# A change to a kernel

A Trainium2 kernel in Tile. Each change is traced through the code before it is run; then its result is given, and at the end why.

## The kernel

This version passes the check below.

~~~python
from contextlib import ExitStack
from itertools import zip_longest
import numpy as np
import concourse.bass as bass
import concourse.tile as tile
from concourse import mybir
from concourse.bass import ts
from concourse.masks import make_identity
from concourse._compat import with_exitstack
F32 = mybir.dt.float32
I32 = mybir.dt.int32
U16 = mybir.dt.uint16
AF = mybir.ActivationFunctionType
ALU = mybir.AluOpType
AX = mybir.AxisListType
P = 128
PATCH, STRIDE = 16, 8
NF = PATCH // 2 + 1
EPS = 1e-5
TERMS = [
    list(range(0, NF, 2)) + [NF + f for f in range(2, NF - 1, 2)],
    list(range(1, NF, 2)) + [NF + f for f in range(1, NF - 1, 2)],
]
CH = len(TERMS[0]) // 2
BQ, BK, BV, DEC, G1, B1, G2, B2, MB1, EB1 = 0, 2, 4, 6, 8, 10, 12, 14, 16, 24
@with_exitstack
def vit_tower_kernel(
    ctx: ExitStack,
    tc: tile.TileContext,
    x: bass.AP,
    coef: bass.AP,
    wtok: bass.AP,
    wqkv: bass.AP,
    vecs: bass.AP,
    w1: bass.AP,
    w2: bass.AP,
    mb2: bass.AP,
    rw: bass.AP,
    wex: bass.AP,
    route_c: bass.AP,
    out: bass.AP,
):
    nc = tc.nc
    B, NBLK, _, XW = x.shape
    D = wtok.shape[2]
    C = P // 2
    H = w1.shape[1]
    E = rw.shape[1]
    KD, KH = D // P, H // P
    J = STRIDE // 2
    TT = 4
    BLK = TT * P
    U = TT // 2
    NV = 8
    NQ = XW // (J * NV) // TT
    S = 2 * P
    NW = wex.shape[1]
    NB = B * NBLK
    NTOK = NB * BLK
    RW = D + 4
    FIRST, DIFF, SECOND, NUMBER = D, D + 1, D + 2, D + 3
    NS = NB - 1
    PERB = 2 * BLK // S
    FULL = [max(0, PERB * n - (E - 1)) for n in range(NS)]
    FULL.append(PERB * NS + E - 1)
    REG = NTOK + S
    SPARE = E - 1
    ROWS = E * REG + SPARE * S
    KMAX = FULL[NS] - FULL[NS - 1]
    const = ctx.enter_context(tc.tile_pool(name="const", bufs=1))
    early = ExitStack()
    emb = early.enter_context(tc.tile_pool(name="emb", bufs=1, side="right"))
    xpool = early.enter_context(tc.tile_pool(name="xp", bufs=1, side="right"))
    p_mm = ctx.enter_context(tc.tile_pool(name="p_mm", bufs=4, space=bass.MemoryType.PSUM))
    p_tm = ctx.enter_context(tc.tile_pool(name="p_tm", bufs=3, space=bass.MemoryType.PSUM))
    p_sm = ctx.enter_context(tc.tile_pool(name="p_sm", bufs=1, space=bass.MemoryType.PSUM))
    ident = const.tile([P, P], F32)
    make_identity(nc, ident)
    def load_x(i):
        xb = xpool.tile([P, XW], F32, name="xb")
        nc.sync.dma_start(out=xb, in_=x[i // NBLK, i % NBLK])
        return xb
    wu = emb.tile([P, 5, J, D], F32)
    with tc.tile_pool(name="prep", bufs=1) as prep:
        cf = prep.tile([P, J, 2 * CH * 2], F32)
        nc.sync.dma_start(out=cf, in_=coef)
        wf = prep.tile([P, 2, CH, D], F32)
        for odd in range(2):
            nc.sync.dma_start(out=wf[:, odd], in_=wtok[:, odd * CH : (odd + 1) * CH, :])
        xs = {0: load_x(0)}
        same = prep.tile([P, C], F32)
        nc.vector.tensor_tensor(same, ident[:, :C], ident[:, C:], ALU.add)
        shape = [P, 2 * CH * 2, C]
        mix = prep.tile([P, J, 2 * CH * 2, C], F32)
        for j in range(J):
            nc.vector.tensor_tensor(
                mix[:, j],
                cf[:, j, :].unsqueeze(2).to_broadcast(shape),
                same.unsqueeze(1).to_broadcast(shape),
                ALU.mult,
            )
        for j in range(J):
            ps = p_mm.tile([P, 2, D], F32, name="mm")
            for odd in range(2):
                for k in range(CH):
                    n = (odd * CH + k) * 2
                    nc.tensor.matmul(
                        ps[:, odd, :],
                        lhsT=mix[:, j, n : n + 2, :].rearrange("p h c -> p (h c)"),
                        rhs=wf[:, odd, k, :],
                        start=k == 0,
                        stop=k == CH - 1,
                    )
            nc.scalar.copy(wu[:, 1:3, j, :], ps)
            E_j, O_j = wu[:, 1, j, :], wu[:, 2, j, :]
            nc.vector.scalar_tensor_tensor(wu[:, 3, j, :], E_j, 3.0, O_j, ALU.mult, ALU.subtract)
            nc.vector.tensor_tensor(wu[:, 0, j, :], E_j, O_j, ALU.add)
            nc.vector.tensor_tensor(wu[:, 4, j, :], E_j, O_j, ALU.subtract)
    vec = const.tile([P, vecs.shape[1]], F32)
    nc.sync.dma_start(out=vec, in_=vecs)
    wqkv_sb = const.tile([P, 3, KD, D], F32)
    nc.sync.dma_start(out=wqkv_sb, in_=wqkv.rearrange("w (k p) d -> p w k d", p=P))
    w1_sb = const.tile([P, KD, H], F32)
    nc.sync.dma_start(out=w1_sb, in_=w1.rearrange("(k p) h -> p k h", p=P))
    w2_sb = const.tile([P, KH, D], F32)
    nc.sync.dma_start(out=w2_sb, in_=w2.rearrange("(k p) d -> p k d", p=P))
    rw_sb = const.tile([P, KD, E], F32)
    nc.sync.dma_start(out=rw_sb, in_=rw.rearrange("(k p) e -> p k e", p=P))
    mb2_sb = const.tile([P, D], F32)
    nc.sync.dma_start(out=mb2_sb, in_=mb2.partition_broadcast(P))
    rc = const.tile([P, 2, P], F32)
    nc.sync.dma_start(out=rc, in_=route_c)
    mhalf = const.tile([P, 2, TT], F32)
    nc.gpsimd.memset(mhalf, -0.5)
    key0 = const.tile([P, TT, E], F32)
    for e in range(E):
        nc.gpsimd.memset(key0[:, :, e : e + 1], float(E - e))
    tile_f = const.tile([1, KMAX], F32)
    nc.gpsimd.iota(tile_f, pattern=[[1, KMAX]], base=0, channel_multiplier=0, allow_small_or_imprecise_dtypes=True)
    ones_e = const.tile([1, E], F32)
    nc.gpsimd.memset(ones_e, 1.0)
    euler = const.tile([P, TT], F32)
    nc.gpsimd.memset(euler, float(np.e))
    first = const.tile([P, E + 1], F32)
    for e in range(E + 1):
        nc.gpsimd.memset(first[:, e : e + 1], float(e * REG))
    cnt = const.tile([P, E], F32)
    nc.gpsimd.tensor_copy(cnt, first[:, :E])
    taken = const.tile([1, E], F32)
    nc.gpsimd.memset(taken, 0.0)
    none = const.tile([P, 2, RW], F32)
    nc.gpsimd.memset(none, 0.0)
    nc.gpsimd.iota(
        none[:, :, NUMBER : NUMBER + 1].bitcast(I32), pattern=[[1, 2]], base=NTOK, channel_multiplier=2
    )
    dram = ctx.enter_context(tc.tile_pool(name="dram", bufs=1, space=bass.MemoryType.DRAM))
    one = ctx.enter_context(tc.tile_pool(name="one", bufs=1))
    two = ctx.enter_context(tc.tile_pool(name="two", bufs=2))
    three = ctx.enter_context(tc.tile_pool(name="three", bufs=3))
    four = ctx.enter_context(tc.tile_pool(name="four", bufs=4))
    six = ctx.enter_context(tc.tile_pool(name="six", bufs=6))
    five = ctx.enter_context(tc.tile_pool(name="five", bufs=5))
    twelve = ctx.enter_context(tc.tile_pool(name="twelve", bufs=12))
    small = ctx.enter_context(tc.tile_pool(name="small", bufs=2))
    def fold(w, g, b, to):
        n, M = w.shape[1], w.shape[3] // P
        ps = p_sm.tile([P, n * M], F32, name="sm")
        for i in range(n):
            for m in range(M):
                for k in range(KD):
                    nc.tensor.matmul(
                        ps[:, i * M + m : i * M + m + 1],
                        lhsT=w[:, i, k, ts(m, P)],
                        rhs=vec[:, b + k : b + k + 1],
                        start=k == 0,
                        stop=k == KD - 1,
                    )
        nc.vector.tensor_tensor(vec[:, to : to + n * M], vec[:, to : to + n * M], ps, ALU.add)
        for k in range(KD):
            nc.scalar.mul(w[:, :, k, :], w[:, :, k, :], vec[:, g + k : g + k + 1])
    class Norm:
        def __init__(self):
            self.st = small.tile([P, TT, 6], F32, name="st")
            self.mv = small.tile([P, TT, 2], F32, name="mv")
        def stats(self, src, t):
            nc.vector.bn_stats(self.st[:, t, :], src[:, t, :])
            nc.vector.bn_aggr(self.mv[:, t, :], self.st[:, t, :])
        def factors_here(self):
            self.rstd = small.tile([P, 1, TT], F32, name="rstd1")
            y, var, t = self.rstd[:, 0, :], self.mv[:, :, 1], self.st[:, :, 0]
            bits = y.bitcast(I32)
            nc.vector.tensor_scalar(var, var, EPS, None, ALU.add)
            nc.vector.tensor_scalar(bits, var.bitcast(I32), 1, None, ALU.arith_shift_right)
            nc.vector.tensor_scalar(bits, bits, -1.0, float(0x5F375A00), ALU.mult, ALU.add)
            for _ in range(3):
                nc.vector.tensor_tensor(t, y, y, ALU.mult)
                nc.vector.scalar_tensor_tensor(t, t, -0.5, var, ALU.mult, ALU.mult)
                nc.vector.scalar_tensor_tensor(y, t, 1.5, y, ALU.add, ALU.mult)
        def factors(self, twice=False):
            n = 2 if twice else 1
            self.rstd = small.tile([P, n, TT], F32, name=f"rstd{n}")
            nc.gpsimd.tensor_scalar(self.rstd[:, 0, :], self.mv[:, :, 1], EPS, None, ALU.add)
            if twice:
                nc.gpsimd.tensor_scalar(
                    self.rstd[:, 1, :], self.mv[:, :, 1], 1.0 + EPS, EPS * EPS, ALU.mult, ALU.add
                )
            nc.gpsimd.tensor_tensor(self.rstd, self.rstd, mhalf[:, 0:n, :], ALU.pow)
        def apply(self, dst, src, i=0):
            for t in range(TT):
                nc.vector.tensor_scalar(
                    dst[:, t, :D],
                    src[:, t, :],
                    self.mv[:, t, 0:1],
                    self.rstd[:, i, t : t + 1],
                    ALU.subtract,
                    ALU.mult,
                )
    def to_features(dst, src):
        for k in range(KD):
            ps = p_mm.tile([P, BLK], F32, name="mm")
            for t in range(TT):
                nc.tensor.transpose(ps[:, ts(t, P)], src[:, t, ts(k, P)], ident)
            nc.scalar.copy(dst[:, k, :], ps)
    def halves(a):
        return [a.bitcast(U16)[:, :, i : 2 * D : 2] for i in (1, 0)]
    class Turn:
        def split(self, src):
            planes = one.tile([P, TT, 2 * D], U16, name="planes")
            for i, half in enumerate(halves(src)):
                nc.scalar.copy(planes[:, :, i * D : (i + 1) * D], half)
            self.start([planes.rearrange("p t d -> p (t d)")])
        def start(self, planes):
            self.turned = one.tile([P, TT, 2, KD, P], U16, name="turned")
            n = TT // len(planes)
            for j, plane in enumerate(planes):
                to = self.turned[:, j * n : (j + 1) * n]
                nc.sync.dma_start(out=to.rearrange("p t i k q -> p (t i k) q"), in_=plane, transpose=True)
        def join(self, dst, copy):
            for k in range(KD):
                to = dst[:, k, :].bitcast(U16).rearrange("p (t q i) -> p i t q", t=TT, i=2)
                for i in range(2):
                    copy(to[:, 1 - i], self.turned[:, :, i, k, :])
    def feature_mm(w, rhs, m):
        ps = p_mm.tile([P, BLK], F32, name="mm")
        for k in range(KD):
            nc.tensor.matmul(ps, lhsT=w[:, k, ts(m, P)], rhs=rhs[:, k, :], start=k == 0, stop=k == KD - 1)
        return ps
    def rows_of(i):
        return out[ts(i, BLK), :].rearrange("(q t) d -> q t d", q=P)
    carry = const.tile([P, KD], F32)
    EARLY = 6
    class Block:
        def __init__(self, i):
            self.i = i
        def differences(self, xb):
            w = J * NV
            s0 = xb[:, : w * (NQ + 1)].rearrange("p (w n) -> p w n", n=NQ + 1)
            s1, s2, s3 = [
                xb[:, w * (NQ * r + 1) : w * (NQ * (r + 1) + 1)].rearrange("p (w n) -> p w n", n=NQ)
                for r in range(1, TT)
            ]
            self.xv = emb.tile([P, 5, w, NQ], F32, name="xv")
            v = [self.xv[:, i] for i in range(5)]
            def more(to, a, by, b):
                nc.vector.scalar_tensor_tensor(to, a, by, b, ALU.mult, ALU.add)
            def less(to, a, b):
                nc.vector.tensor_tensor(to, a, b, ALU.subtract)
            less(v[1], s3, s2)
            less(v[2], s2, s1)
            more(v[2], v[2], -2.0, v[1])
            more(v[1], s1, -2.0, v[1])
            less(v[3], s3, s1)
            less(v[0], s0[:, :, :NQ], s2)
            more(v[0], v[0], 2.0, v[3])
            less(v[4], s0[:, :, 1:], s2)
            more(v[4], v[3], -2.0, v[4])
        def embed(self):
            xv = self.xv.rearrange("p i (j w) n -> p i j (w n)", j=J)
            self.h = three.tile([P, TT, D], F32, name="h")
            h = [self.h[:, t, :] for t in range(TT)]
            def products(which):
                ps = p_tm.tile([P, 2, D], F32, name="tm")
                for n, i in enumerate(which):
                    for j in range(J):
                        nc.tensor.matmul(
                            ps[:, n, :], lhsT=xv[:, i, j, :], rhs=wu[:, i, j, :], start=j == 0, stop=j == J - 1
                        )
                return ps
            def scaled(to, a, by, b, op):
                nc.vector.scalar_tensor_tensor(to, a, by, b, ALU.mult, op)
            ab = emb.tile([P, 2, D], F32, name="ab")
            nc.scalar.copy(ab, products((1, 2)))
            a, b = ab[:, 0, :], ab[:, 1, :]
            p, q = h[0], h[3]
            scaled(p, b, 1.0 / 3, a, ALU.add)
            scaled(q, b, -1.0 / 3, a, ALU.add)
            yield
            ps = products((3, 0))
            c, m0 = ps[:, 0, :], ps[:, 1, :]
            norm = Norm()
            scaled(h[2], c, 2.0 / 3, p, ALU.subtract)
            scaled(h[1], c, 1.0 / 3, q, ALU.subtract)
            scaled(h[0], m0, 0.5, p, ALU.subtract)
            scaled(h[0], c, 1.0 / 6, h[0], ALU.add)
            scaled(h[3], c, 4.0 / 3, q, ALU.subtract)
            for t in range(TT - 1):
                norm.stats(self.h, t)
            yield
            nc.vector.tensor_tensor(h[3], products((4,))[:, 0, :], h[3], ALU.add)
            norm.stats(self.h, TT - 1)
            norm.factors(twice=True)
            yield
            self.z = one.tile([P, TT, D], F32, name="z")
            self.zz = one.tile([P, TT, D], F32, name="zz")
            norm.apply(self.zz, self.h, 1)
            norm.apply(self.z, self.h, 0)
        def split1(self):
            if self.i < EARLY:
                return
            self.turn = Turn()
            self.turn.split(self.zz)
        def features1(self):
            self.hT = two.tile([P, KD, BLK], F32, name="hT")
            if self.i < EARLY or self.i == NS:
                to_features(self.hT, self.zz)
                return
            self.turn.join(self.hT, nc.vector.tensor_copy)
        def retention(self, m):
            if m == 0:
                self.kv = one.tile([P, KD, BLK], F32, name="kv")
                self.ret = one.tile([P, KD, BLK], F32, name="ret")
            ks = two.tile([P, BLK], F32, name="ks")
            at = slice(m, m + 1)
            def tiles_order(a):
                return a.rearrange("p (r w) -> p w r", r=TT)
            def own_order(a):
                return a.rearrange("p (w r) -> p w r", r=TT)
            pk = feature_mm(wqkv_sb[:, 1], self.hT, m)
            nc.scalar.activation(own_order(ks), tiles_order(pk), AF.Identity, bias=vec[:, BK + m : BK + m + 1])
            pv = feature_mm(wqkv_sb[:, 2], self.hT, m)
            nc.vector.scalar_tensor_tensor(
                own_order(self.kv[:, m, :]),
                tiles_order(pv),
                vec[:, BV + m : BV + m + 1],
                own_order(ks),
                ALU.add,
                ALU.mult,
            )
            nc.vector.tensor_tensor_scan(
                ks,
                vec[:, DEC + m : DEC + m + 1].to_broadcast([P, BLK]),
                self.kv[:, m, :],
                0.0 if self.i % NBLK == 0 else carry[:, at],
                ALU.mult,
                ALU.add,
            )
            nc.vector.tensor_copy(carry[:, at], ks[:, BLK - 1 : BLK])
            pq = feature_mm(wqkv_sb[:, 0], self.hT, m)
            nc.vector.scalar_tensor_tensor(
                tiles_order(self.ret[:, m, :]),
                tiles_order(pq),
                vec[:, BQ + m : BQ + m + 1],
                own_order(ks),
                ALU.add,
                ALU.mult,
            )
        def residual(self):
            norm = Norm()
            for u in range(U):
                ps = p_tm.tile([P, 2, D], F32, name="tm")
                for i in range(2):
                    for k in range(KD):
                        nc.tensor.transpose(
                            ps[:, i, ts(k, P)], self.ret[:, k, ts(2 * u + i, P)], ident
                        )
                nc.vector.tensor_tensor(self.z[:, ts(u, 2), :], ps, self.z[:, ts(u, 2), :], ALU.add)
                for i in range(2):
                    norm.stats(self.z, 2 * u + i)
            norm.factors_here()
            self.zz = one.tile([P, TT, D], F32, name="zz")
            norm.apply(self.zz, self.z)
        def sum_up(self):
            nc.vector.tensor_tensor(self.h, self.h, self.z, ALU.add)
            nc.vector.tensor_tensor(self.h, self.h, mb2_sb.unsqueeze(1).to_broadcast([P, TT, D]), ALU.add)
        def split2(self):
            if self.i < EARLY:
                return
            self.turn = Turn()
            self.turn.split(self.zz)
        def features2(self):
            self.hT = two.tile([P, KD, BLK], F32, name="hT")
            if self.i < EARLY or self.i == NS:
                to_features(self.hT, self.zz)
                return
            self.turn.join(self.hT, nc.scalar.copy)
        def mlp_in(self, m):
            if m == 0:
                self.aT = one.tile([P, KH, BLK], F32, name="aT")
            ps = feature_mm(w1_sb, self.hT, m)
            nc.scalar.activation(self.aT[:, m, :], ps, AF.Relu, bias=vec[:, MB1 + m : MB1 + m + 1])
        def mlp_out(self, u, between=None):
            if u == 0:
                self.norm = Norm()
            ps = p_tm.tile([P, 2, D], F32, name="tm")
            for i in range(2):
                if i and between:
                    between()
                for k in range(KH):
                    nc.tensor.matmul(
                        ps[:, i, :],
                        lhsT=self.aT[:, k, ts(u * 2 + i, P)],
                        rhs=w2_sb[:, k, :],
                        start=k == 0,
                        stop=k == KH - 1,
                    )
            nc.vector.tensor_tensor(self.h[:, ts(u, 2), :], ps, self.h[:, ts(u, 2), :], ALU.add)
            for i in range(2):
                self.norm.stats(self.h, u * 2 + i)
            if u == U - 1:
                self.norm.factors_here() if self.i >= NS - 1 else self.norm.factors()
                self.tok = one.tile([P, TT, D], F32, name="tok")
                self.norm.apply(self.tok, self.h)
                if self.i == NS:
                    nc.vector.tensor_tensor(self.h, self.h, self.tok, ALU.add)
                    return
                mean, rstd = self.norm.mv[:, :, 0], self.norm.rstd[:, 0, :]
                self.by = small.tile([P, 2, TT], F32, name="by")
                nc.vector.tensor_scalar(self.by[:, 0, :], rstd, 1.0, None, ALU.add)
                nc.vector.scalar_tensor_tensor(self.by[:, 1, :], mean, -1.0, rstd, ALU.mult, ALU.mult)
        def store(self):
            by = self.by
            for t in range(TT):
                nc.scalar.activation(
                    self.h[:, t, :],
                    self.h[:, t, :],
                    AF.Identity,
                    bias=by[:, 1, t : t + 1],
                    scale=by[:, 0, t : t + 1],
                )
            self.stored = nc.sync.dma_start(out=rows_of(self.i), in_=self.h)
            unordered("sums", self.stored, ())
        def rows(self):
            self.row = two.tile([P, TT, RW], I32, name="row")
            for i, half in enumerate(halves(self.tok)):
                nc.scalar.copy(self.row.bitcast(U16)[:, :, i * D : (i + 1) * D], half)
            nc.gpsimd.iota(
                self.row[:, :, NUMBER : NUMBER + 1],
                pattern=[[1, TT]],
                base=self.i * BLK,
                channel_multiplier=TT,
            )
        def turn3(self):
            self.turn = Turn()
            self.turn.start([self.row.bitcast(U16)[:, t, : 2 * D] for t in range(TT)])
        def join3(self):
            self.tokT = one.tile([P, KD, BLK], F32, name="tokT")
            self.turn.join(self.tokT, nc.vector.tensor_copy)
        def features3(self):
            self.tokT = one.tile([P, KD, BLK], F32, name="tokT")
            to_features(self.tokT, self.tok)
        def logits(self, t):
            if t == 0:
                self.lg = p_sm.tile([P, TT, E], F32, name="sm")
            for k in range(KD):
                nc.tensor.matmul(
                    self.lg[:, t, :],
                    lhsT=self.tokT[:, k, ts(t, P)],
                    rhs=rw_sb[:, k, :],
                    start=k == 0,
                    stop=k == KD - 1,
                )
        def choose(self):
            ps = self.lg
            shape = [P, TT, E]
            def wide(a):
                return a.unsqueeze(2).to_broadcast(shape)
            lg = small.tile(shape, F32, name="lg")
            top = small.tile([P, TT], F32, name="top")
            if self.i == NS:
                first_key = small.tile([P, TT], F32, name="first_key")
            else:
                first_key = self.row.bitcast(F32)[:, :, FIRST]
            nc.vector.tensor_copy(lg, ps)
            nc.vector.tensor_reduce(top, lg, AX.X, ALU.max)
            nc.vector.tensor_tensor(lg, lg, wide(top), ALU.subtract)
            key = small.tile(shape, F32, name="key")
            self.oh = oh = small.tile([P, 2, TT, E], F32, name="oh")
            nc.vector.scalar_tensor_tensor(key, lg, 0.0, key0, ALU.is_equal, ALU.mult)
            nc.vector.tensor_reduce(first_key, key, AX.X, ALU.max)
            nc.vector.tensor_tensor(oh[:, 0], key, wide(first_key), ALU.is_equal)
            nc.vector.scalar_tensor_tensor(lg, oh[:, 0], -3.0e38, lg, ALU.mult, ALU.add)
            second = small.tile([P, TT], F32, name="second")
            nc.vector.tensor_reduce(second, lg, AX.X, ALU.max)
            nc.vector.tensor_tensor(key, lg, wide(second), ALU.is_equal)
            nc.vector.tensor_tensor(key, key, key0, ALU.mult)
            nc.vector.tensor_reduce(top, key, AX.X, ALU.max)
            nc.vector.tensor_tensor(oh[:, 1], key, wide(top), ALU.is_equal)
            self.both = small.tile(shape, F32, name="both")
            nc.vector.tensor_tensor(self.both, oh[:, 0], oh[:, 1], ALU.add)
            self.ex = small.tile([P, TT], F32, name="ex")
            nc.gpsimd.tensor_tensor(self.ex, euler, second, ALU.pow)
        def weights(self, diff, second):
            share = small.tile([P, TT], F32, name="share")
            nc.vector.tensor_scalar(share, self.ex, 1.0, None, ALU.add)
            nc.vector.reciprocal(share, share)
            nc.vector.tensor_tensor(second, share, self.ex, ALU.mult)
            nc.vector.tensor_tensor(diff, share, second, ALU.subtract)
        def combine(self):
            diff = small.tile([P, TT], F32, name="diff")
            second = small.tile([P, TT], F32, name="second")
            self.weights(diff, second)
            shape = [P, TT, E]
            self.share = self.both
            nc.vector.tensor_tensor(self.share, self.both, second.unsqueeze(2).to_broadcast(shape), ALU.mult)
            first = self.oh[:, 0]
            nc.vector.tensor_tensor(first, first, diff.unsqueeze(2).to_broadcast(shape), ALU.mult)
            nc.vector.tensor_tensor(self.share, self.share, first, ALU.add)
        def place(self):
            oh = self.oh
            ps = p_sm.tile([P, 2, TT, E], F32, name="sm")
            for i in range(2):
                nc.tensor.matmul(ps[:, i], lhsT=rc[:, i, :], rhs=self.both, start=True, stop=True)
            before = small.tile([P, TT, E], F32, name="before")
            nc.vector.tensor_copy(before[:, 0, :], cnt)
            for t in range(TT):
                upto = cnt if t == TT - 1 else before[:, t + 1, :]
                nc.vector.tensor_tensor(upto, ps[:, 1, t, :], before[:, t, :], ALU.add)
            nc.vector.tensor_tensor(before, ps[:, 0], before, ALU.add)
            nc.vector.tensor_tensor(oh, oh, before.unsqueeze(1).to_broadcast([P, 2, TT, E]), ALU.mult)
            to = small.tile([P, 2, TT], I32, name="to")
            rowf = small.tile([P, 2, TT], F32, name="rowf")
            nc.vector.tensor_reduce(rowf, oh, AX.X, ALU.add)
            nc.vector.tensor_copy(to, rowf)
            self.weights(self.row.bitcast(F32)[:, :, DIFF], self.row.bitcast(F32)[:, :, SECOND])
            writes = []
            for t in range(TT):
                for c in range(2):
                    write = nc.gpsimd.indirect_dma_start(
                        out=xbuf,
                        out_offset=bass.IndirectOffsetOnAxis(ap=to[:, c, t : t + 1], axis=0),
                        in_=self.row[:, t, :],
                        in_offset=None,
                    )
                    unordered("rows", write, ())
                    writes.append(write)
            if self.i == 0:
                spare = xbuf[E * REG :, :].rearrange("(i p c) d -> p i (c d)", i=SPARE, p=P)
                zeros = none.rearrange("p c d -> p (c d)").unsqueeze(1).to_broadcast([P, SPARE, 2 * RW])
                write = nc.sync.dma_start(out=spare, in_=zeros.bitcast(I32))
                unordered("rows", write, ())
                writes.append(write)
                write = nc.sync.dma_start(
                    out=out[NTOK:, :].rearrange("(p c) d -> p c d", p=P), in_=none[:, :, :D]
                )
                unordered("sums", write, ())
            return writes
        def pads(self, writes):
            ends = small.tile([1, E], I32, name="ends")
            nc.vector.tensor_copy(ends, cnt[0:1, :])
            for e in range(E):
                end = nc.sync.value_load(ends[:, e : e + 1], min_val=e * REG, max_val=e * REG + NTOK)
                pad = xbuf[bass.ds(end, S), :].rearrange("(p c) d -> p c d", p=P)
                write = nc.sync.dma_start(out=pad, in_=none.bitcast(I32))
                unordered("rows", write, ())
                writes.append(write)
    def after(what, others):
        for other in others:
            tc.add_manual_dep(
                what.ins,
                other.ins.name,
                mybir.DependencyInfo(mybir.DependencyClass.Sync, mybir.DependencyReason.DATA),
                reason="rows",
            )
    def unordered(name, what, others):
        tc.declare_no_dep(what.ins, group=name, keep=[o.ins for o in others], reason="rows of their own")
        after(what, others)
        tc.add_to_no_dep_group(name, what.ins)
    xbuf = dram.tile([ROWS, RW], I32, name="xbuf")
    def take(n, block, writes):
        k = FULL[n] - FULL[n - 1]
        if not k:
            return
        full = small.tile([1, E], F32, name="full")
        nc.vector.tensor_tensor(full, cnt[0:1, :], first[0:1, :E], ALU.subtract)
        if n == NS:
            nc.vector.tensor_scalar(full, full, float(S - 1), None, ALU.add)
        whole = small.tile([1, E], I32, name="whole")
        nc.vector.tensor_copy(whole, full)
        nc.vector.tensor_scalar(whole, whole, S.bit_length() - 1, None, ALU.arith_shift_right)
        nc.vector.tensor_copy(full, whole)
        nc.vector.tensor_tensor(full, full, taken, ALU.subtract)
        upto = small.tile([1, E + 1], F32, name="upto")
        nc.vector.memset(upto[:, 0:1], 0.0)
        nc.vector.tensor_tensor_scan(upto[:, 1:], ones_e, full, 0.0, ALU.mult, ALU.add)
        base = small.tile([1, E + 1], F32, name="base")
        nc.vector.tensor_tensor(base[:, :E], taken, upto[:, :E], ALU.subtract)
        nc.vector.tensor_scalar(base[:, E:], upto[:, E:], -1.0, None, ALU.mult)
        nc.vector.scalar_tensor_tensor(base, base, float(S), first[0:1, :], ALU.mult, ALU.add)
        step = small.tile([1, E], F32, name="step")
        nc.vector.tensor_tensor(step, base[:, 1:], base[:, :E], ALU.subtract)
        shape = [1, k, E]
        past = small.tile([1, KMAX, E], F32, name="past")[:, :k, :]
        nc.vector.tensor_tensor(
            past,
            tile_f[:, :k].unsqueeze(2).to_broadcast(shape),
            upto[:, 1:].unsqueeze(1).to_broadcast(shape),
            ALU.is_ge,
        )
        table_f = small.tile([1, 2, KMAX], F32, name="table_f")[:, :, :k]
        nc.vector.tensor_reduce(table_f[:, 0, :], past, AX.X, ALU.add)
        nc.vector.tensor_tensor(past, past, step.unsqueeze(1).to_broadcast(shape), ALU.mult)
        nc.vector.tensor_reduce(table_f[:, 1, :], past, AX.X, ALU.add)
        nc.vector.scalar_tensor_tensor(
            table_f[:, 1, :], tile_f[:, :k], float(S), table_f[:, 1, :], ALU.mult, ALU.add
        )
        table = four.tile([1, 3, KMAX], I32, name="table")[:, :, :k]
        nc.vector.tensor_scalar(table[:, 0, :], table_f[:, 0, :], float(P), float((E - 1) * P), ALU.mult, ALU.min)
        nc.vector.tensor_scalar(table[:, 1, :], table_f[:, 1, :], base[:, 0:1], None, ALU.add)
        if block.i >= NS - 1:
            nc.vector.tensor_scalar(table[:, 2, :], table_f[:, 0, :], float(E - 1), None, ALU.min)
        if n < NS:
            nc.vector.tensor_scalar(upto, upto, float(k), None, ALU.min)
            nc.vector.tensor_tensor(taken, taken, upto[:, 1:], ALU.add)
            nc.vector.tensor_tensor(taken, taken, upto[:, :E], ALU.subtract)
        for t in range(k):
            tiles.append(Tile(table, t, block, writes if t == 0 else []))
    bank, loaded = [], []
    def load_bank():
        early.close()
        late = ctx.enter_context(tc.tile_pool(name="late", bufs=1, side="right"))
        bank.append(late.tile([P, E, NW], F32, name="bank"))
        for e in range(E):
            nc.scalar.dma_start(out=bank[0][:, e, :], in_=wex[ts(e, P), :])
            loaded.append(e)
            yield
    AHEAD = 4
    tiles = []
    added = []
    class Tile:
        def __init__(self, table, t, block, writes):
            self.table, self.t, self.block, self.writes = table, t, block, writes
        def load(self):
            t = self.t
            self.w = five.tile([P, NW], F32, name="w")
            if self.block.i < NS - 1:
                wrow = nc.sync.value_load(self.table[:, 0, t : t + 1], min_val=0, max_val=(E - 1) * P)
                nc.sync.dma_start(out=self.w, in_=wex[bass.ds(wrow, P), :])
            def rows():
                row = nc.sync.value_load(self.table[:, 1, t : t + 1], min_val=0, max_val=ROWS - S)
                return xbuf[bass.ds(row, S), :]
            self.xh = six.tile([P, 2 * KD, S], U16, name="xh")
            read = nc.sync.dma_start(out=self.xh, in_=rows().bitcast(U16)[:, : 2 * D], transpose=True)
            unordered("rows", read, self.writes)
            self.xg = twelve.tile([P, 2, RW - D], I32, name="xg")
            read = nc.sync.dma_start(out=self.xg, in_=rows()[:, D:].rearrange("(c p) d -> p c d", p=P))
            unordered("rows", read, self.writes)
        def fetch(self):
            if self.block.i >= NS - 1:
                assert len(loaded) == E
                t = self.t
                engine, copy = ((nc.vector, nc.vector.tensor_copy), (nc.scalar, nc.scalar.copy))[t % 2]
                e = engine.value_load(self.table[:, 2, t : t + 1], min_val=0, max_val=E - 1)
                copy(self.w.unsqueeze(1), bank[0][:, bass.ds(e, 1), :])
        def turn(self):
            self.xT = two.tile([P, KD, S], F32, name="xT")
            halves = self.xT.rearrange("p k s -> p (k s)").bitcast(U16).rearrange("p (k s i) -> p k s i", k=KD, i=2)
            for i in range(2):
                nc.scalar.copy(halves[:, :, :, 1 - i], self.xh[:, i * KD : (i + 1) * KD, :])
        def enter(self):
            self.ge = two.tile([P, KD, S], F32, name="ge")
            ps = p_mm.tile([P, KD, S], F32, name="mm")
            for m in range(KD):
                for k in range(KD):
                    nc.tensor.matmul(
                        ps[:, m, :],
                        lhsT=self.w[:, k * D + m * P : k * D + (m + 1) * P],
                        rhs=self.xT[:, k, :],
                        start=k == 0,
                        stop=k == KD - 1,
                    )
            for m in range(KD):
                nc.scalar.activation(
                    self.ge[:, m, :], ps[:, m, :], AF.Gelu, bias=self.w[:, 5 * D + m : 5 * D + m + 1]
                )
        def leave(self):
            w = self.w
            self.ps = ps = p_tm.tile([P, 2, D], F32, name="tm")
            for c in range(2):
                for k in range(KD):
                    nc.tensor.matmul(
                        ps[:, c, :],
                        lhsT=self.ge[:, k, ts(c, P)],
                        rhs=w[:, (2 + k) * D : (3 + k) * D],
                        start=k == 0,
                        stop=k == KD - 1,
                    )
        def sums(self):
            w, ps = self.w, self.ps
            share = small.tile([P, 2], F32, name="tile_share")
            tag = w[:, 5 * D + KD : 5 * D + KD + 1]
            nc.vector.scalar_tensor_tensor(
                share, self.xg.bitcast(F32)[:, :, FIRST - D], tag, self.xg.bitcast(F32)[:, :, DIFF - D], ALU.is_equal, ALU.mult
            )
            nc.vector.tensor_tensor(share, share, self.xg.bitcast(F32)[:, :, SECOND - D], ALU.add)
            y = four.tile([P, 2, D], F32, name="y")
            nc.vector.tensor_tensor(y, ps, w[:, 4 * D : 5 * D].unsqueeze(1).to_broadcast([P, 2, D]), ALU.add)
            for c in range(2):
                nc.vector.tensor_scalar(y[:, c, :], y[:, c, :], share[:, c : c + 1], None, ALU.mult)
            before = added[-2:] + [self.block.stored]
            for c in range(2):
                add = nc.gpsimd.indirect_dma_start(
                    out=out,
                    out_offset=bass.IndirectOffsetOnAxis(
                        ap=self.xg[:, c, NUMBER - D : NUMBER - D + 1], axis=0
                    ),
                    in_=y[:, c, :],
                    in_offset=None,
                    compute_op=ALU.add,
                )
                unordered("sums", add, before)
                added.append(add)
    class Expert:
        def __init__(self, e, block):
            self.e, self.block = e, block
        def load(self):
            self.w = bank[0][:, self.e, :]
        def fetch(self):
            pass
        def turn(self):
            pass
        def enter(self):
            self.ge = one.tile([P, KD, BLK], F32, name=("kv", "ret")[self.e % 2])
            for m in range(KD):
                ps = p_mm.tile([P, BLK], F32, name="mm")
                for k in range(KD):
                    nc.tensor.matmul(
                        ps,
                        lhsT=self.w[:, k * D + m * P : k * D + (m + 1) * P],
                        rhs=self.block.tokT[:, k, :],
                        start=k == 0,
                        stop=k == KD - 1,
                    )
                nc.scalar.activation(
                    self.ge[:, m, :], ps, AF.Gelu, bias=self.w[:, 5 * D + m : 5 * D + m + 1]
                )
        def leave(self):
            w, h = self.w, self.block.h
            for u in range(U):
                ps = p_tm.tile([P, 2, D], F32, name="tm")
                for i in range(2):
                    for k in range(KD):
                        nc.tensor.matmul(
                            ps[:, i, :],
                            lhsT=self.ge[:, k, ts(2 * u + i, P)],
                            rhs=w[:, (2 + k) * D : (3 + k) * D],
                            start=k == 0,
                            stop=k == KD - 1,
                        )
                y = one.tile([P, U, D], F32, name="zz")
                nc.vector.tensor_tensor(
                    y, ps, w[:, 4 * D : 5 * D].unsqueeze(1).to_broadcast([P, 2, D]), ALU.add
                )
                for i in range(2):
                    t = 2 * u + i
                    share = self.block.share[:, t, self.e : self.e + 1]
                    nc.vector.scalar_tensor_tensor(h[:, t, :], y[:, i, :], share, h[:, t, :], ALU.mult, ALU.add)
                if self.e == E - 1:
                    queue = nc.sync if u else nc.scalar
                    store = queue.dma_start(
                        out=rows_of(self.block.i)[:, ts(u, 2), :], in_=h[:, ts(u, 2), :]
                    )
                    unordered("sums", store, ())
        def sums(self):
            pass
    at = dict(load=0, fetch=0, turn=0, enter=0, leave=0, sums=0)
    def advance(what, upto):
        while at[what] < min(upto, len(tiles)):
            getattr(tiles[at[what]], what)()
            at[what] += 1
    def expert_step(fetch=True, sums=True):
        n = at["enter"]
        advance("load", n + AHEAD)
        advance("turn", n + 2)
        advance("enter", n + 1)
        advance("leave", n)
        if sums:
            advance("sums", n)
        if fetch:
            advance("fetch", n + AHEAD)
    blocks = [Block(i) for i in range(NB)]
    LEFT = 3
    def slot(known):
        if len(tiles) - at["enter"] > LEFT and at["enter"] + 2 <= known:
            expert_step()
    MANUAL = {
        mybir.EngineType.SP,
        mybir.EngineType.PE,
        mybir.EngineType.DVE,
        mybir.EngineType.Activation,
    }
    with tc.manual_schedule(engines=MANUAL):
        blocks[0].differences(xs.pop(0))
        xs[1] = load_x(1)
        for i in range(NS):
            new = blocks[i]
            known = len(tiles)
            mid = blocks[i - 1] if i >= 1 else None
            old = blocks[i - 2] if i >= 2 else None
            embed = new.embed()
            next(embed)
            if at["enter"] == 0:
                advance("turn", 2)
            if mid:
                mid.features2()
            if old:
                old.rows()
                old.turn3()
                old.store()
            next(embed)
            next(embed)
            if mid:
                mid.sum_up()
            next(embed, None)
            slot(known)
            if old:
                old.join3()
            if i == 0:
                fold(wqkv_sb, G1, B1, BQ)
            for m in range(KH):
                if mid:
                    mid.mlp_in(m)
                if m == 1:
                    new.split1()
                if m == TT - 1:
                    slot(known)
                if m == KH - 3:
                    blocks[i + 1].differences(xs.pop(i + 1))
                    new.features1()
            if i == NS - 1:
                slot(known)
            if old:
                for t in range(TT):
                    old.logits(t)
            for m in range(KD):
                new.retention(m)
                if old and m == 0:
                    old.choose()
            if old:
                take(old.i + 1, old, old.place())
            if i + 2 < NB:
                xs[i + 2] = load_x(i + 2)
            slot(known)
            if mid:
                mid.mlp_out(0)
            new.residual()
            slot(known)
            if at["enter"] == 0:
                advance("load", 2)
            if i == 0:
                fold(w1_sb.unsqueeze(1), G2, B2, MB1)
            else:
                new.split2()
            if mid:
                mid.mlp_out(1)
        last, mid, old = blocks[NS], blocks[NS - 1], blocks[NS - 2]
        embed = last.embed()
        next(embed)
        mid.features2()
        old.rows()
        old.turn3()
        old.store()
        next(embed)
        next(embed)
        mid.sum_up()
        next(embed, None)
        expert_step()
        weights = load_bank()
        old.join3()
        for m in range(KH):
            mid.mlp_in(m)
            if m in (1, 5):
                next(weights)
            if m == TT - 1:
                expert_step()
            if m == KH - 3:
                last.features1()
        next(weights)
        for t in range(TT):
            old.logits(t)
        old.choose()
        expert_step()
        writes = old.place()
        next(weights)
        last.retention(0)
        mid.mlp_out(0)
        next(weights)
        take(NS - 1, old, writes)
        expert_step()
        mid.mlp_out(1)
        next(weights)
        last.retention(1)
        mid.features3()
        next(weights)
        expert_step()
        mid.rows()
        for t in range(TT):
            mid.logits(t)
        mid.choose()
        next(weights)
        expert_step(fetch=False, sums=False)
        writes = mid.place()
        mid.pads(writes)
        advance("sums", at["leave"])
        last.residual()
        expert_step(fetch=False)
        take(NS, mid, writes)
        expert_step(fetch=False)
        last.features2()
        mid.store()
        last.sum_up()
        for m in range(KH):
            last.mlp_in(m)
            if m == TT - 1:
                expert_step()
        expert_step()
        last.mlp_out(0, expert_step)
        expert_step()
        last.mlp_out(1, expert_step)
        rest = tiles[at["load"] :]
        del tiles[at["load"] :]
        for e in range(E):
            tiles.extend(rest[len(rest) * e // (E - 1) : len(rest) * (e + 1) // (E - 1)])
            tiles.append(Expert(e, last))
        expert_step()
        expert_step()
        last.features3()
        for t in range(TT):
            last.logits(t)
        last.choose()
        last.combine()
        while at["sums"] < len(tiles):
            expert_step()
def _dft():
    t = np.arange(STRIDE)[:, None]
    f = np.arange(NF)[None, :]
    a = 2 * np.pi * ((t * f) % PATCH) / PATCH
    full = np.concatenate([np.cos(a), -np.sin(a)], axis=1) / np.sqrt(PATCH)
    full = full[:, np.concatenate(TERMS)].reshape(2, STRIDE // 2, 2, CH, 2)
    full = full.transpose(4, 1, 2, 3, 0).reshape(2, STRIDE // 2, -1)
    return np.ascontiguousarray(np.repeat(full, P // 2, axis=0).astype(np.float32))
def _terms(w):
    w = w.T.reshape(2 * NF, P // 2, -1)[np.concatenate(TERMS)]
    return w.reshape(2 * CH, P, -1).transpose(1, 0, 2)
def _experts(w1, w2, b1, b2):
    E, D, _ = w1.shape
    parts = [w.reshape(E, -1, P, D).transpose(0, 2, 1, 3).reshape(E, P, -1) for w in (w1, w2)]
    tag = np.repeat(np.arange(E, 0, -1, dtype=np.float32)[:, None, None], P, axis=1)
    parts += [np.repeat(b2[:, None, :], P, axis=1), b1.reshape(E, -1, P).transpose(0, 2, 1), tag]
    return np.concatenate(parts, axis=2).reshape(E * P, -1)
def _segments(x):
    B, C, T, V = x.shape
    x = np.concatenate([x, np.repeat(x[:, :, -1:], STRIDE, axis=2)], axis=2)
    x = x.reshape(B, C, T // STRIDE + 1, 2, STRIDE // 2, V // 8, 8).transpose(0, 5, 3, 1, 4, 6, 2)
    parts = [x[..., r::4] for r in range(4)]
    parts = [p.reshape(B, V // 8, 2 * C, -1) for p in parts]
    return np.concatenate(parts, axis=3)
def kernel(**inputs):
    import concourse.bacc as bacc
    from concourse.bass_utils import run_bass_kernel_spmd
    a = {k.removeprefix("L0_"): np.asarray(v) for k, v in inputs.items()}
    def columns(v):
        return v.reshape(-1, P).T
    vecs = [
        columns(a[n])
        for n in (
            "attn_bq",
            "attn_bk",
            "attn_bv",
            "attn_decay",
            "attn_ln1_g",
            "attn_ln1_b",
            "attn_ln2_g",
            "attn_ln2_b",
            "attn_b1",
            "ffn_b1",
        )
    ]
    given = {
        "x": _segments(a["x"]),
        "coef": _dft(),
        "wtok": _terms(a["tok_W"]),
        "wqkv": np.stack([a["attn_Wq"].T, a["attn_Wk"].T, a["attn_Wv"].T]),
        "vecs": np.concatenate(vecs, axis=1),
        "w1": a["attn_W1"].T,
        "w2": a["attn_W2"].T,
        "mb2": a["attn_b2"],
        "rw": a["ffn_router_w"].T,
        "wex": _experts(a["ffn_w1"], a["ffn_w2"], a["ffn_b1"], a["ffn_b2"]),
        "route_c": np.stack([np.triu(np.ones((P, P)), 1), np.ones((P, P))], axis=1).astype(np.float32),
    }
    B, C, T, V = a["x"].shape
    nc = bacc.Bacc("TRN2", target_bir_lowering=False, num_devices=1)
    arrays, args = {}, []
    for name, v in given.items():
        arrays[f"in_{name}"] = np.ascontiguousarray(v)
        args.append(nc.dram_tensor(f"in_{name}", v.shape, F32, kind="ExternalInput").ap())
    n, D = B * V * (T // STRIDE), a["tok_W"].shape[0]
    shape = (n + 256, D)
    args.append(nc.dram_tensor("out_0", shape, F32, kind="ExternalOutput").ap())
    with tile.TileContext(nc) as tc:
        vit_tower_kernel(tc, *args)
    r = run_bass_kernel_spmd(nc, [arrays], core_ids=[0])
    return np.asarray(r.results[0]["out_0"])[:n].reshape(B, -1, D)
~~~

## The check

Each version is built for the chip and then run in the instruction-level simulator with its race detector on. The run must end, and the outputs must be finite and agree with the reference within bounds. A version can fail by a data race, a semaphore race, a deadlock, NaN or inf, wrong values, a read of memory that it has not written, or a refusal by the build. The simulator fills memory that was never written with NaN and refuses most reads of bytes that still belong to an earlier tile. Tile gives a tile its slot at its first write; tiles of one tag take their slots in the order in which the code first writes them, while other ready work may be reordered; a deadlock over slots is found when the kernel is built.

## Change 1, to the kernel above

~~~diff
--- before.py
+++ after.py
@@ -406,7 +406,7 @@
                 if i and between:
                     between()
                 for k in range(KH):
-                    nc.tensor.matmul(
+                    last_product[0] = nc.tensor.matmul(
                         ps[:, i, :],
                         lhsT=self.aT[:, k, ts(u * 2 + i, P)],
                         rhs=w2_sb[:, k, :],
@@ -515,7 +515,7 @@
             first = self.oh[:, 0]
             nc.vector.tensor_tensor(first, first, diff.unsqueeze(2).to_broadcast(shape), ALU.mult)
             nc.vector.tensor_tensor(self.share, self.share, first, ALU.add)
-        def place(self):
+        def place(self, at_once=True):
             oh = self.oh
             ps = p_sm.tile([P, 2, TT, E], F32, name="sm")
             for i in range(2):
@@ -532,18 +532,26 @@
             nc.vector.tensor_reduce(rowf, oh, AX.X, ALU.add)
             nc.vector.tensor_copy(to, rowf)
             self.weights(self.row.bitcast(F32)[:, :, DIFF], self.row.bitcast(F32)[:, :, SECOND])
-            writes = []
-            for t in range(TT):
+            self.to, self.writes, self.put = to, [], 0
+            if at_once:
+                self.scatter(TT)
+            return self.writes
+        def scatter(self, upto, anchor=None):
+            writes = self.writes
+            for t in range(self.put, upto):
                 for c in range(2):
                     write = nc.gpsimd.indirect_dma_start(
                         out=xbuf,
-                        out_offset=bass.IndirectOffsetOnAxis(ap=to[:, c, t : t + 1], axis=0),
+                        out_offset=bass.IndirectOffsetOnAxis(ap=self.to[:, c, t : t + 1], axis=0),
                         in_=self.row[:, t, :],
                         in_offset=None,
                     )
                     unordered("rows", write, ())
+                    if anchor is not None:
+                        after(write, [anchor])
                     writes.append(write)
-            if self.i == 0:
+            self.put = upto
+            if upto == TT and self.i == 0:
                 spare = xbuf[E * REG :, :].rearrange("(i p c) d -> p i (c d)", i=SPARE, p=P)
                 zeros = none.rearrange("p c d -> p (c d)").unsqueeze(1).to_broadcast([P, SPARE, 2 * RW])
                 write = nc.sync.dma_start(out=spare, in_=zeros.bitcast(I32))
@@ -553,7 +561,6 @@
                     out=out[NTOK:, :].rearrange("(p c) d -> p c d", p=P), in_=none[:, :, :D]
                 )
                 unordered("sums", write, ())
-            return writes
         def pads(self, writes):
             ends = small.tile([1, E], I32, name="ends")
             nc.vector.tensor_copy(ends, cnt[0:1, :])
@@ -634,6 +641,7 @@
             loaded.append(e)
             yield
     AHEAD = 4
+    last_product = [None]
     tiles = []
     added = []
     class Tile:
@@ -687,7 +695,7 @@
             self.ps = ps = p_tm.tile([P, 2, D], F32, name="tm")
             for c in range(2):
                 for k in range(KD):
-                    nc.tensor.matmul(
+                    last_product[0] = nc.tensor.matmul(
                         ps[:, c, :],
                         lhsT=self.ge[:, k, ts(c, P)],
                         rhs=w[:, (2 + k) * D : (3 + k) * D],
@@ -846,14 +854,21 @@
                 if old and m == 0:
                     old.choose()
             if old:
-                take(old.i + 1, old, old.place())
+                take(old.i + 1, old, old.place(at_once=False))
+                old.scatter(1)
             if i + 2 < NB:
                 xs[i + 2] = load_x(i + 2)
             slot(known)
+            if old:
+                old.scatter(2, last_product[0])
             if mid:
                 mid.mlp_out(0)
+            if old:
+                old.scatter(3, last_product[0])
             new.residual()
             slot(known)
+            if old:
+                old.scatter(4, last_product[0])
             if at["enter"] == 0:
                 advance("load", 2)
             if i == 0:
~~~

### Trace

1. Hunks, in order.
 - `mlp_out`: each matmul handle goes into `last_product[0]`. Operands are unchanged.
 - `place(self, at_once=True)`: gains a flag.
 - The scatter loop moves to `scatter(upto, anchor)`. It uses `self.to`, `self.writes`, `self.put`, the DRAM buffer `xbuf`, group "rows", and a Sync edge from `anchor`.
 - The `self.i == 0` spare writes move under `upto == TT`, and `return writes` moves.
 - `last_product = [None]` is added beside `AHEAD`.
 - `Tile.leave`: matmul handles are recorded.
 - Main loop: `place(at_once=False)`, then `scatter(1)`, then `scatter(2..4, last_product[0])` after the first `slot`, after `mlp_out(0)` and after the second `slot`.

2. Names. `last_product` is a list in the enclosing function, and both `mlp_out` and `leave` assign an item of it, so no local rebinding occurs. It is set before any call, since the methods run only inside the manual schedule. `self.to` is set in `place`, before any `scatter`. The names resolve.

3. Is each (t, c) row written once? `self.put` runs 0, 1, 2, 3, 4: `scatter(1)` does t=0, `scatter(2)` t=1, `scatter(3)` t=2, `scatter(4)` t=3. Two writes each gives eight. The tail calls `old.place()` and `mid.place()` with the default, so all eight go out at once there. For block 0, at i=2, the spare write comes with `scatter(4)`. The count agrees with the old code.

4. Can an anchor make a cycle? The anchor is a matmul already emitted. At i=2 the anchor of `scatter(2)` is the last product of `mid.mlp_out(1)` from i=1; later it is a `leave` or `mlp_out` matmul. The write waits on an earlier PE instruction, and no matmul already emitted needs that write. No cycle appears from this edge.

5. Are `to` and `row` still alive at `scatter(4)`? `to` comes from `small`, two slots, one first write per `place`, and `place` runs once per trip. `row` comes from `two`, written once per trip by `old.rows()`. All four scatters fall in the trip that writes them, so neither slot is recycled before its reads are emitted.

6. Sizes needed for the load order. `vecs` gives two columns to each of BQ, BK and so on, so KD = 2, and MB1=16 to EB1=24 gives KH = 8. The tail calls `next(weights)` eight times before the first `fetch` that asserts `len(loaded) == E`, so E = 8 fits. BLK = 512, S = 256, PERB = 4. FULL[n] = max(0, 4n − 7) for n < NS: 0, 0, 1, 5, 9, 13. NB is not printed, but `EARLY = 6` together with the split paths suggests that NB exceeds 6.

7. How does a tile learn its writes? `take` passes the list: `Tile(table, t, block, writes if t == 0 else [])`. It is the same list object as `self.writes`, so later appends show through it. But `load` copies its contents when called: `unordered("rows", read, self.writes)` builds `keep=[o.ins for o in others]` and loops in `after`. A write appended after `load` runs gets no edge to the read. Question: can `load` of a new tile run before `scatter(4)`?

8. Trips by hand.
 - i=2: `take(1)`, k=0, no tiles.
 - i=3: `take(2)`, k=1, so len=1 with known=0. `slot` needs `len(tiles) - at["enter"] > LEFT`, and 1 > 3 is false. After `scatter(4)`, `advance("load", 2)` loads tile 0. It sees all eight writes.
 - i=4: known=1. The early slots fail on 1 > 3. `take(3)`, k=4, len=5. The slot test is 5 > 3, but `at["enter"] + 2 <= known` is 2 <= 1, false. `advance("load", 2)` after `scatter(4)` loads tile 1, the t=0 tile of this take, with eight writes. These trips are safe.

9. i=5, known=5, enter=0, two tiles loaded. The slot after embed: 5 > 3 and 2 <= 5, so `expert_step` runs with n=0, loading to 4, and enter becomes 1. The slot at m=3: 4 > 3 and 3 <= 5, n=1, loading to 5, and enter becomes 2. Then `take(4, ...)` has k=4 and len=9, and `old.scatter(1)` puts two writes in the list. (Were NS−1 equal to 5, the extra slot would test 3 > 3 and fail.)

10. Next line: `slot(known)`. It tests 9 − 2 = 7 > 3 and 4 <= 5, both true. `expert_step` with n=2 calls `advance("load", 6)`, which loads tile 5, the t=0 tile of `take(4)`. At that moment `self.writes` holds two of eight writes. Both reads, `xh` and `xg`, get edges to the t=0 scatters only.

11. The second `slot`, after `residual`: 6 > 3 and 5 <= 5, so n=3 loads tile 6. That tile has t=1 and `writes` empty, and it runs before `scatter(4)`. So tiles 5 and 6 are read from `xbuf` while six, then two, scatters of block 3 are not yet emitted.

12. Does anything else order those scatters against the reads? Each scatter calls `unordered("rows", write, ())`, which declares no dependency in the group and keeps none. The reads are in the same group. The anchor ties a scatter to a matmul, such as `leave` of tile 1, and not to the read of tile 5. Reads go on the SP queue and writes on the GpSimd queue; the Trainium skill's page on DMA says that only the completion semaphore orders one DMA against another that touches its bytes, not a shared engine or queue. Nothing closes this.

13. Do the bytes overlap? `full` comes from `cnt`, which `place` has already advanced by the whole block, all four token tiles. A tile that becomes full with block 3 therefore likely covers rows its t=1..3 scatters will write. An older leftover full tile might avoid them, but the order runs by expert from `upto`, and later trips repeat the pattern: enter follows four per trip and new tiles keep being loaded in the first slot. Overlap on some tile is close to certain.

14. Consequences. The read takes rows the late scatter has yet to fill: never-written DRAM, for `xh` and for `xg`, whose row numbers index the indirect add. This is a symptom of the same missing order.

15. Weighing. Names, counts, slots and anchors hold. The fault is the list copied at `load` time before it is complete, first at i=5 on tile 5. The race between the `xbuf` reads and the later scatters is present on every schedule. Unwritten data from the same rows is the competing first report. The forecast is a data race.

Verdict before the run: it fails with a data race (chance of passing: 4 in 100).

### Result

The version failed with a data race.

~~~text
RaceCondition: Single-core race (core 0)
READ(xbuf_224) without proper synchronization with prior op WRITE(xbuf_224) that updates DMASW4_49 to 64, but this READ only waited on DMASW4_49 >= 48. Both are SDMA packets (numbered per (queue, engine) ring, over the whole run, in the order their producers registered them): prior is packet #28 on SWDGE queue 0 (qPoolDynamic) engine 0; current is packets on HWDGE queue of SP (qSPDynamicHW) engines 0,1,2,3,4,5,6,7,8,9,10,11,12,13,14,15 (#56 on engine 0): different DMA queues, and nothing but a waited semaphore orders packets across queues. Remedy: wait the earlier DMA's semaphore before issuin [cut]
Prior Instruction I-2348 :  PL DMACopy wait:S[PE_49]>=648 out=[dt.int32@xbuf_224_set:[[260, 134912], [1, 260]]] in=[dt.int32@row_1908_set+260:[[1040, 128], [1, 260]], dt.int32@to_2238_set+1:[[8, 128], [1, 1]], R[Pool_last_index_2346]] queue=qPoolDynamic mode=Copy oob_is_err=True cce_op=AluOpType.bypass single_packet=False ant_dge_precooked=False  update:S[DMASW4_49]+=16
Current Instruction I-2305 :  SP DmaTransposeAnt wait:S[DMASW2_49]>=64 out=[dt.uint16@xh_2295_set:[[1024, 128], [256, 4], [1, 256]]] in=[dt.uint16@xbuf_224_set:R[SP_tmp_24416][[520, 256], [1, 512]]] tile_src_rows=16 tile_src_cols=128  update:S[DMAHW0_49]+=16
~~~

## Trying a fix

Step 10 found it: I-2305 fills `xh` from `xbuf_224` waiting only for `DMASW2_49` >= 64, while I-2348 (`row` +260, `to` +1: t=1, c=0) brings `DMASW4_49` to 64. Loads must follow `scatter(4)`; capping slots at `known` keeps the spread scatters and the steps.

~~~diff
--- before.py
+++ after.py
@@ -786,7 +786,7 @@
             getattr(tiles[at[what]], what)()
             at[what] += 1
-    def expert_step(fetch=True, sums=True):
+    def expert_step(fetch=True, sums=True, known=None):
         n = at["enter"]
-        advance("load", n + AHEAD)
+        advance("load", n + AHEAD if known is None else min(n + AHEAD, known))
         advance("turn", n + 2)
         advance("enter", n + 1)
@@ -800,5 +800,5 @@
     def slot(known):
         if len(tiles) - at["enter"] > LEFT and at["enter"] + 2 <= known:
-            expert_step()
+            expert_step(known=known)
     MANUAL = {
         mybir.EngineType.SP,
~~~

Tiles beyond `known` now load in the next trip or the tail, when their list holds all eight writes. The slot test `at["enter"] + 2 <= known` still gives `turn` and `enter` loaded tiles, and early `fetch` calls do nothing for these blocks. At n=4 tile 7 reuses the `w` of tile 2, whose sums are already emitted. The remaining risk is a second race from scatters interleaved with the adds on Pool, or changed order on SP. Chance of passing: 82 in 100.

The patched version passed the check.

The run confirms that capping the loads in `slot` at `known` leaves no race that the check reports; the patched version was not run on a chip. It cures the fault and keeps the spread, anchored scatters, but gives up the early loading of new tiles in the two later slots. The forecast's "next trip or the tail" misses tiles 0 and 1: `advance("load", 2)` loads them in trips 3 and 4, after `scatter(4)`. The try's "waiting only for `DMASW2_49` >= 64" is also too narrow: that is the wait printed on I-2305, and the message itself counts a wait for `DMASW4_49` >= 48, which stops short of I-2348's 64.

## Why change 1 failed

The deciding rule, in the message and the Trainium skill's DMA page: only the completion semaphore orders these DMAs. An edge to that semaphore exists only for the writes that `self.writes` lists when `load` copies it.

In the passing kernel the same `load` line was safe because `place` issued all eight writes before `take` built a tile. A chip could read rows not yet scattered wherever the indexed rows overlap (not run).

The trace in hindsight. Step 10 decided it, with step 7, and both hold.

Step 6 only inferred that NB exceeds 6, and the message bears it out: 134912 rows with E = 8 give NTOK = 16384, hence NB = 32.

On step 13's "close to certain" overlap, the message names no particular shared row: the pattern printed for the write spans all 134912 rows of `xbuf`. Step 14's unfilled rows are not shown either: the message lists the write as the prior operation.

To carry over. When a batch of writes is split and issued later, and readers receive their dependencies by copying a list at load time, run the loop by hand to check that every write whose bytes a reader may touch is in the list before that reader copies it, or is ordered before the reader in another way.
